# A change to a kernel

A Trainium2 kernel in Tile. Each change is traced through the code before it is run; then its result is given, and at the end why.

## The inputs

From the reference program:

~~~python
kernel_name = 'mk_gnn_ffn_d1_gnn_r8_61dbb5'
~~~

The reference program's inputs, by name, type and shape:

~~~text
x: float32 [1250, 512]
src: int32 [41250]
dst: int32 [41250]
L0_gnn_W1: float32 [128, 512]
L0_gnn_b1: float32 [128]
L0_gnn_W2: float32 [64, 128]
L0_gnn_b2: float32 [64]
L0_gnn_Wd1: float32 [128, 64]
L0_gnn_bd1: float32 [128]
L0_gnn_Wd2: float32 [256, 128]
L0_gnn_bd2: float32 [256]
L0_gnn_Wd3: float32 [512, 256]
L0_gnn_bd3: float32 [512]
L0_ffn_expert_weights: float32 [512, 2]
L0_ffn_expert_indices: int32 [512, 2]
L0_ffn_w1: float32 [8, 512, 256]
L0_ffn_w2: float32 [8, 256, 512]
~~~

## The kernel

This version passes the check below. Parts that the changes do not touch are left out, as marked.

~~~python
from contextlib import ExitStack
import concourse.bass as bass
import concourse.tile as tile
from concourse import mybir
from concourse.masks import make_identity
from concourse._compat import with_exitstack
F32 = mybir.dt.float32
F16 = mybir.dt.float16
BF16 = mybir.dt.bfloat16
U16 = mybir.dt.uint16
I32 = mybir.dt.int32
AF = mybir.ActivationFunctionType
OP = mybir.AluOpType
P = 128
LN_EPS = 1e-5
def kernel_body(tc, *args):
    nc = tc.nc
    with tc.tile_pool(name="flag", bufs=1) as pool:
        flag = pool.tile([1, 1], I32, name="flag")
        sorted_path(tc, flag, *args)
        missed = nc.values_load(flag[0:1, 0:1], min_val=0, max_val=1)
        with tc.If(missed == 1):
            general_path(tc, *args)
GN = 6
SL = 256
WIN = 896
GB = 8
# ... lines 28 to 35 stand in the diff
    tc: tile.TileContext,
    flag: bass.AP,
    x: bass.AP,
    src: bass.AP,
    dst: bass.AP,
    W1T: bass.AP,
# ... lines 42 to 50 left out
    ew: bass.AP,
    ei: bass.AP,
    w1: bass.AP,
    w2: bass.AP,
    out: bass.AP,
):
    nc = tc.nc
    N, D = x.shape
    E = src.shape[0]
    HID = W1T.shape[1]
    LAT = W2T.shape[1]
    D1 = Wd1T.shape[1]
    D2 = Wd2T.shape[1]
    NT = (N + P - 1) // P
    KD = D // P
    K2 = D2 // P
    TOK, TOPK = ew.shape
    TT = TOK // P
    NE, _, FF = w1.shape
    KF = FF // P
    assert HID == P and D1 == P and D == 512 and TOK == 512 and 2 * LAT == P
    NG = (N + GN - 1) // GN
    LASTG = (NG - 1) // SG * SG
    CG = (NG + 1) // 2
# ... lines 75 to 81 stand in the diff
    chunks = [(c, min(512, N - c)) for c in range(0, N, 512)]
# ... lines 83 to 92 stand in the diff
    wring = ctx.enter_context(tc.tile_pool(name="wring", bufs=WAHEAD))
    work = ctx.enter_context(tc.tile_pool(name="work", bufs=2))
    dram = ctx.enter_context(tc.tile_pool(name="dram", bufs=1, space=bass.MemoryType.DRAM))
    held = ctx.enter_context(tc.tile_pool(name="held", bufs=len(chunks), space=bass.MemoryType.PSUM))
    graph_only = ctx.enter_context(ExitStack())
    graph = graph_only.enter_context(tc.tile_pool(name="graph", bufs=1))
    ohp = graph_only.enter_context(tc.tile_pool(name="ohp", bufs=3))
    accs = graph_only.enter_context(tc.tile_pool(name="accs", bufs=2, space=bass.MemoryType.PSUM))
    mixed = graph_only.enter_context(tc.tile_pool(name="mixed", bufs=3, space=bass.MemoryType.PSUM))
    def held_bank(name):
        return held.tile([P, 512], F32, tag="held", name=name)
    def bank(name):
        return mixed.tile([P, 512], F32, tag="mixed", name=name)
    slope = (GN * E) // N
    half = WIN // 2
    last = E - WIN
    win = graph.tile([CG, 2, WIN], I32)
    rest = []
    for c in range(2):
# ... lines 112 to 114 left out
        cuts = sorted({0, lo, hi, inner[-1] + 1, CG})
        for a, b in zip(cuts[:-1], cuts[1:]):
            step = starts[a + 1] - starts[a] if b - a > 1 else 0
            assert all(starts[p] == starts[a] + step * (p - a) for p in range(a, b))
            piece = (
                win[a:b, c, :],
                bass.AP(tensor=dst.tensor, offset=dst.offset + starts[a], ap=[[step, b - a], [1, WIN]]),
# ... lines 122 to 124 left out
            else:
                rest.append(piece)
    for to, of in rest:
        nc.scalar.dma_start(out=to, in_=of)
    xs = big.tile([P, NT, D], F32)
    W1s = const.tile([P, KD, HID], F32)
    SOON = 5
    def load_x(t, q):
        q.dma_start(out=xs[: rows(t), t, :], in_=x[t * P : t * P + rows(t)])
    for t in range(SOON):
# ... lines 135 to 140 stand in the diff
    )
    iota_m = const.tile([P, P], F16)
    nc.gpsimd.iota(
        iota_m, pattern=[[1, P]], base=0, channel_multiplier=0, allow_small_or_imprecise_dtypes=True
    )
    iota_n = const.tile([P, GN, NT], F16)
    nc.gpsimd.iota(
        iota_n,
        pattern=[[TW, GN], [1, NT]],
# ... lines 150 to 157 left out
    nc.vector.tensor_scalar(node0, gi, float(GN), None, op0=OP.mult)
    first = const.tile([CG, 2], F32)
    nc.vector.tensor_scalar(first, gi, float(slope), float(half), op0=OP.mult, op1=OP.subtract)
    nc.vector.tensor_scalar(first, first, 0.0, float(last), op0=OP.max, op1=OP.min)
    lead = const.tile([CG, 2, 2], F32)
    nc.vector.tensor_scalar(lead[:, 0, :], gi, -float(GN), None, op0=OP.mult)
    nc.vector.tensor_scalar(lead[:, 1, :], gi, -float(GN * TW), None, op0=OP.mult)
# ... lines 165 to 168 left out
    eps = const.tile([P, 1], F32)
    nc.vector.memset(eps, LN_EPS)
    warm = const.tile([P, 1], F32)
    nc.scalar.activation(warm, eps, AF.Sqrt)
# ... lines 173 to 181 left out
    h2 = graph.tile([P, NT, LAT], F32)
    if NF < NT:
        edge = rows(NF) // 32 * 32
# ... lines 185 to 190 left out
    lates = [graph.tile([P, SG, NK], F16, name=f"on1_{i}") for i in range(3)]
    for late in lates:
        nc.vector.memset(late, 0.0)
    iota_d = graph.tile([P, 2, HT * CG, GN], F16)
    for c in range(2):
        nc.vector.tensor_copy(
            iota_d[:, c], iota_m[:, :GN].unsqueeze(1).broadcast_to([P, HT * CG, GN])
        )
    nc.vector.memset(iota_d[:, 0, CG:, :LATE], -1.0)
    nc.vector.memset(iota_d[:, 1, CG:LASTG, :LATE], -1.0)
    less = const.tile([CG, 2], F32)
    begin = const.tile([CG, 2], I32)
    sg = graph.tile([CG, 2, SL], I32)
    dg = graph.tile([CG, 2, SL], I32)
    winh = win.bitcast(U16).rearrange("p c (w two) -> p c w two", two=2)
    for c in range(2):
        junk = graph.tile([CG, WIN], F16, tag="junk", name=f"junk{c}")
        nc.vector.tensor_scalar(
# ... lines 209 to 213 left out
            op1=OP.add,
            accum_out=less[:, c : c + 1],
        )
        nc.vector.tensor_scalar(
            begin[:, c : c + 1],
            less[:, c : c + 1],
            first[:, c : c + 1],
            float(E - SL),
            op0=OP.add,
            op1=OP.min,
        )
        for a, to in ((dst, dg), (src, sg)):
            nc.gpsimd.indirect_dma_start(
                out=to[:, c, :],
                out_offset=None,
                in_=a.rearrange("(o e) -> o e", o=1),
                in_offset=bass.IndirectOffsetOnAxis(ap=begin[:, c : c + 1], axis=1),
            )
    PER = 512 // HID
    products = [held_bank(f"ph{j}") for j in range((NT + PER - 1) // PER)]
    def statistics(t):
        r = rows(t)
# ... lines 236 to 240 left out
    def center(t):
        r = rows(t)
        centered[t] = work.tile([P, D], F32, tag="xc", name=f"xc{t}")
# ... lines 244 to 246 left out
    def turned(t):
        r = rows(t)
# ... lines 249 to 251 left out
        pt = bank(f"pt{t}").rearrange("p (k r) -> p k r", k=KD)
        for k in range(KD):
            nc.tensor.transpose(pt[:, k, :r], xc[:r, k * P : (k + 1) * P], ident[:r, :r])
        xTs[t] = work.tile([P, KD, P], F32, tag="xT", name=f"xT{t}")
        nc.scalar.copy(xTs[t][:, :, :r], pt[:, :, :r])
    def product(t):
        r = rows(t)
        xT = xTs.pop(t)
        to = products[t // PER][:r, (t % PER) * HID : (t % PER + 1) * HID]
        for k in range(KD):
            nc.tensor.matmul(to, xT[:, k, :r], W1s[:, k, :], start=(k == 0), stop=(k == KD - 1))
# ... lines 263 to 265 left out
    def keys(c):
# ... lines 267 to 271 left out
        nc.scalar.activation(
            scaled, dg[:, c, :], AF.Identity, bias=lead[:, 1, c : c + 1], scale=float(TW)
# ... lines 274 to 278 left out
    def more_keys(c, key_d, scaled):
        def new(dt, name):
            return graph.tile([CG, SL], dt, tag=name, name=f"{name}{c}")
        hi7 = new(I32, "hi7")
        nc.vector.tensor_single_scalar(hi7, sg[:, c, :], 7, op=OP.logical_shift_right)
        key_m = new(F16, "key_m")
        nc.vector.scalar_tensor_tensor(
            key_m, hi7, float(-P), sg[:, c, :], op0=OP.mult, op1=OP.add
# ... lines 287 to 290 left out
    def turn_keys(c, key_m, key_n, key_d):
        for key, to, name, copy in (
            (key_m, keys_m, "m", nc.scalar.copy),
            (key_n, keys_n, "n", nc.scalar.copy if c else nc.vector.tensor_copy),
            (key_d, keys_d, "d", nc.scalar.copy),
        ):
# ... lines 297 to 306 left out
            if name == "d":
                copy(to[:, c], view.unsqueeze(2).broadcast_to([P, HT * CG, 2]))
            else:
                view = view.rearrange("p (h g) -> p g h", h=HT)
                copy(to[:, c * CG : (c + 1) * CG], view.unsqueeze(3).broadcast_to([P, CG, HT, 4]))
    line = dram.tile([NT * P], F32, name="line")
    drow = big.tile([P, N], F32)
    rrow = win.rearrange("p c w -> p (c w)").bitcast(F32)[0:1, :N]
    ohd = graph.tile([P, HT, 2 * CG, GN], F16)
    def degree_rows(c):
        nc.vector.tensor_tensor(
# ... lines 318 to 321 left out
            .unsqueeze(3)
            .broadcast_to([P, HT, CG, GN // 2, 2]),
            op=OP.is_equal,
        )
    nodes = ohd.rearrange("p h g i -> p h (g i)")
    def degree_sums():
        pd = bank("pd")
        for t in range(NT):
            r = rows(t)
# ... lines 331 to 338 left out
        for r, ts in ((P, slice(0, NF)), (rows(NT - 1), slice(NF, NT))):
            nc.scalar.activation(root[:r, ts], pd[:r, ts], AF.Sqrt, bias=ones[:r])
        for r, ts in ((P, slice(0, NF)), (rows(NT - 1), slice(NF, NT))):
            nc.scalar.copy(deg[:r, ts], pd[:r, ts])
    def degree_row():
        for c, w in chunks:
            pr = bank(f"pr{c}")
# ... lines 346 to 350 left out
    def degree_inverse():
# ... lines 352 to 354 left out
        nc.sync.dma_start(
            out=drow, in_=bass.AP(tensor=line.tensor, offset=line.offset, ap=[[0, P], [1, N]])
# ... lines 357 to 359 left out
    def cut(h, parts, name):
        r, n = h.shape[0], h.free_size()
        low = work.tile([P, 512], F32, tag="low32", name=f"low{name}")[:r, :n]
        low = low.rearrange("p (a b) -> p a b", b=h.shape[2])
        nc.scalar.copy(parts[0], h)
        def middle():
            nc.vector.tensor_sub(low, h, parts[0])
            nc.scalar.copy(parts[1], low)
            cuts.append((slot[0], lambda: nc.vector.tensor_sub(parts[2], low, parts[1])))
        cuts.append((slot[0], middle))
    def cut_on():
        ready = [c for c in cuts if c[0] < slot[0]][:2]
        for c in ready:
# ... lines 373 to 379 left out
    def deviations(a, b):
        nc.scalar.activation(sd[:, a:b], mv[:, a:b, 1], AF.Sqrt, bias=eps)
    def scales(a, b):
        nc.vector.reciprocal(scale[:, a:b], sd[:, a:b])
        nc.vector.scalar_tensor_tensor(
            scale[:, a:b], scale[:, a:b], -1.0, dcol[:, a:b], op0=OP.mult, op1=OP.mult
        )
    def scaled_parts(j):
        ts = range(j * PER, min(NT, (j + 1) * PER))
        for t in ts:
            r = rows(t)
            nc.scalar.mul(
                hs[:r, t, :],
                products[j][:r, (t - ts[0]) * HID : (t - ts[0] + 1) * HID],
                scale[:r, t : t + 1],
            )
        s = slice(ts[0], ts[-1] + 1)
        cut(hs[:, s, :], [q[:, s, :] for q in hp], f"h{j}")
    T = big.tile([P, NT, NG * GN], BF16)
    supers = [(g, min(SG, NG - g)) for g in range(0, NG, SG)]
    def onehot(to, iota, key):
        n = iota.shape[1]
        j = key.shape[1]
        nc.vector.tensor_tensor(
            to.rearrange("p j (a f) -> p j a f", f=4),
            iota.rearrange("p (a f) -> p a f", f=4).unsqueeze(1).broadcast_to([P, j, n // 4, 4]),
            key.unsqueeze(2).broadcast_to([P, j, n // 4, 4]),
            op=OP.is_equal,
        )
    def source_rows(g0, ng):
        om = ohp.tile([P, SG * HT, P], F16, tag="om", name=f"om{g0}")
# ... lines 411 to 413 left out
    def target_rows(g0, ng):
        on0 = ohp.tile([P, SG, NK], F16, tag="on0", name=f"on0_{g0}")
        onehot(on0[:, :ng], iota_n, keys_n[:, g0 : g0 + ng, 0, :])
        on1 = lates[g0 // SG % len(lates)]
        n0 = LATE * NT if g0 < LASTG else 0
        onehot(on1[:, :ng, n0:], iota_n[:, n0:], keys_n[:, g0 : g0 + ng, 1, :])
        return on0, on1
    def count(g0, ng, oh, at):
        om, on0, on1 = oh
        acc = accs.tile([P, 512], F32, tag="acc", name=f"acc{g0}")
        for g in range(ng):
            n0 = g * NK
            nc.tensor.matmul(
                acc[:, n0 : n0 + NK], om[:, (at + g) * HT, :], on0[:, at + g, :], start=True, stop=False
            )
            nc.tensor.matmul(
                acc[:, n0 : n0 + NK],
                om[:, (at + g) * HT + 1, :],
                on1[:, at + g, :],
# ... lines 433 to 435 left out
        nc.scalar.copy(
            T[:, :, g0 * GN : (g0 + ng) * GN],
            acc[:, : ng * NK].rearrange("p (d t) -> p t d", t=NT),
        )
    pieces = []
    def fill(n):
        for _ in range(min(n, len(pieces))):
            pieces.pop(0)()
# ... lines 444 to 450 stand in the diff
        loops = []
        if hi > lo:
            loop = identb[:r, lo - t * P : hi - t * P]
            loops = [(s, m, loop, lo - c, hi - c) for s, m in stationaries]
# ... lines 455 to 461 stand in the diff
                stop=stop and i == len(order) - 1,
            )
    def first_layer(c, w):
        box = {}
        def part(t):
            if t == 0:
                box["ps"] = bank(f"l1_{c}")
                nc.tensor.matmul(
                    box["ps"][:, :w], b1r, rrow[:, c : c + w], start=True, stop=False
                )
            spread(box["ps"], c, w, t, [(q, HID) for q in hp], False, t == NT - 1)
        def finish():
# ... lines 474 to 480 stand in the diff
                nc.tensor.matmul(
                    p2[:r, j : j + LAT], h1T[:, t * P : t * P + r], W2s, start=True, stop=True
                )
            for t in ts:
                r = rows(t)
                j = (t - ts[0]) * LAT
                nc.scalar.mul(h2[:r, t, :], p2[:r, j : j + LAT], dcol2[:r, t : t + 1])
            s = slice(ts[0], ts[-1] + 1)
            cut(h2[:, s, :], [h2hm[:, s, :LAT], h2hm[:, s, LAT:], h2lo[:, s, :]], f"g{c}")
        pieces.extend([lambda t=t: part(t) for t in range(NT)])
        pieces.append(finish)
        pieces.append(second)
    sums = {}
    def second_parts(c, w, ts, thick):
        def part(t):
# ... lines 496 to 517 stand in the diff
    center(1)
    first_keys = keys(0)
    turned(0)
    turned(1)
    product(0)
    product(1)
# ... lines 524 to 533 left out
    W2s = const.tile([P, LAT], F32)
    nc.sync.dma_start(out=W2s, in_=W2T)
    Wd1s = const.tile([P, D1], F32)
    for k in range(2):
        nc.sync.dma_start(out=Wd1s[k * LAT : (k + 1) * LAT, :], in_=Wd1T)
# ... lines 539 to 543 left out
    nc.sync.dma_start(out=b1r, in_=b1.rearrange("(o f) -> o f", o=1))
    b2s = column(b2, LAT, "b2s")
    bd1s = column(bd1, D1, "bd1s")
    bd2s = [column(bd2[k * P : (k + 1) * P], P, f"bd2s{k}") for k in range(K2)]
    nc.sync.dma_start(out=Wd2s, in_=Wd2T)
    nc.sync.dma_start(out=Wd3s, in_=Wd3T.rearrange("(k p) f -> p k f", p=P))
# ... lines 550 to 557 stand in the diff
    bias1 = const.tile([P, 1], F32)
    def latent_bias():
        pb = bank("pb")
        nc.tensor.matmul(pb[:, 0:1], Wd1s[:LAT], b2s, start=True, stop=True)
        nc.scalar.activation(bias1, pb[:, 0:1], AF.Identity, bias=bd1s)
    BL = TT * TOPK
    oh = const.tile([P, BL, NE], F16)
    upto = const.tile([P, BL + 1, NE], F16)
    tri = const.tile([P, P], F16)
    every = const.tile([P, P], F16)
    ids = const.tile([P, BL], F32)
    info = const.tile([P, BL, 5], BF16)
    ranks = const.tile([P, BL, NE], F32)
# ... lines 571 to 581 stand in the diff
        pool.affine_select(
            out=tri,
            in_=tri,
            pattern=[[1, P]],
            compare_op=OP.is_gt,
            fill=0.0,
            base=0,
            channel_multiplier=-1,
        )
        pool.memset(every, 1.0)
        pool.memset(upto[:, 0, :], 0.0)
        pool.iota(
            row, pattern=[[0, 1]], base=0, channel_multiplier=1, allow_small_or_imprecise_dtypes=True
        )
        e = const.tile([P, TT, TOPK], F32, name="e")
        diff = const.tile([P, TT], F32, name="diff")
        share = const.tile([P, TT, TOPK], F32, name="share")
        a = const.tile([P, TT], F32, name="wa")
        b = const.tile([P, TT], F32, name="wb")
        pool.tensor_copy(e, eis)
        pool.tensor_sub(diff, e[:, :, 0], e[:, :, 1])
        pair = ids.rearrange("p (t k) -> p t k", k=TOPK)
# ... lines 604 to 611 stand in the diff
        for k in range(TOPK):
# ... lines 613 to 621 stand in the diff
            )
        run = oh
        for i, step in enumerate((1, 2, 4)):
            to = upto[:, 1:] if step == 4 else const.tile([P, BL, NE], F16, name=f"run{i}")
            pool.tensor_copy(to[:, :step], run[:, :step])
            pool.tensor_add(to[:, step:], run[:, step:], run[:, : BL - step])
            run = to
        base = const.tile([P, BL], F32, name="base")
        pool.iota(
            base,
            pattern=[[P, TT], [0, TOPK]],
            base=-TOK,
# ... lines 634 to 637 left out
        pool.tensor_copy(info[:, :, 1], row.broadcast_to([P, BL]))
        left = share.rearrange("p t k -> p (t k)")
# ... lines 640 to 643 left out
    def router_ranks():
        pr = bank("pr")[:, : BL * NE]
        nc.tensor.matmul(
            pr, every, upto[:, :BL].rearrange("p b e -> p (b e)"), start=True, stop=False
        )
        nc.tensor.matmul(pr, tri, oh.rearrange("p b e -> p (b e)"), start=False, stop=True)
        nc.scalar.copy(ranks, pr.rearrange("p (b e) -> p b e", e=NE))
    def router_places():
        pool.tensor_mul(ranks, ranks, oh)
        n = NE
        while n > 1:
            n //= 2
            pool.tensor_add(ranks[:, :, :n], ranks[:, :, :n], ranks[:, :, n : 2 * n])
        rank = ranks[:, :, 0]
        def new(name):
# ... lines 659 to 675 stand in the diff
        chunks_of = chunk.rearrange("p (t k) -> p t k", k=TOPK)
        pool.tensor_sub(refused[:, BL:], chunks_of[:, :, 0], chunks_of[:, :, 1])
        pool.tensor_single_scalar(refused[:, BL:], refused[:, BL:], 0.0, op=OP.is_equal)
        none = new("none")
        pool.tensor_single_scalar(none, refused[:, :BL], float(ST), op=OP.mult)
        pool.tensor_add(chunk, chunk, none)
        pool.tensor_single_scalar(none[:, :TT], refused[:, BL:], float(2 * ST), op=OP.mult)
        pool.tensor_add(chunks_of[:, :, 1], chunks_of[:, :, 1], none[:, :TT])
        in_chunk = const.tile([P, BL, ST], BF16, name="in_chunk")
        for b in range(BL):
            pool.tensor_scalar(
                at_row[:, b, :], iota_m, at[:, b : b + 1], None, op0=OP.is_equal
            )
            pool.tensor_scalar(
                in_chunk[:, b, :], iota_m[:, :ST], chunk[:, b : b + 1], None, op0=OP.is_equal
            )
        pool.tensor_tensor(
            parts,
            in_chunk.unsqueeze(2).broadcast_to([P, BL, 5, ST]),
            info.unsqueeze(3).broadcast_to([P, BL, 5, ST]),
# ... lines 696 to 723 stand in the diff
    plan = {
        (0, 0): both(product, 3) + [lambda: turn_keys(1, *late_keys)],
        (0, 2): both(statistics, 5),
        (0, 1): both(turned, 4, 5),
        (0, 3): both(statistics, 6) + both(degree_rows, 0, 1),
        (1, 0): both(product, 4) + [degree_sums] + both(turned, 6),
        (1, 2): [degree_inverse] + both(statistics, 7),
        (1, 1): [lambda: deviations(0, SPLIT)] + both(product, 5) + both(turned, 7),
        (1, 3): both(statistics, 8) + [lambda: scales(0, SPLIT), weights],
        (2, 0): both(product, 6) + both(turned, 8) + both(scaled_parts, 0),
        (2, 2): both(statistics, 9),
        (2, 1): [lambda: deviations(SPLIT, NT)] + both(product, 7) + both(turned, 9),
        (2, 3): [lambda: scales(SPLIT, NT)],
        (3, 0): both(product, 8) + both(scaled_parts, 1),
# ... lines 738 to 744 stand in the diff
    for k, (g0, ng) in enumerate(supers):
        om, on0, on1 = made.pop(k)
        for at in range(0, SG, GB):
            if k + 1 < len(supers):
                if at == 0:
                    ahead = (source_rows(*supers[k + 1]),)
                else:
                    made[k + 1] = (*ahead, *target_rows(*supers[k + 1]))
            if at < ng:
                count(g0 + at, min(GB, ng - at), (om, on0, on1), at)
# ... lines 755 to 766 stand in the diff
    def add_last_bias(t):
        r = rows(t)
        nc.vector.tensor_add(xs[:r, t, :], xs[:r, t, :], bd3s[:r])
    for t in range(TT):
        add_last_bias(t)
    begun = done // P
    half = TT + 2
    fill(len(pieces))
    first_layer(done, N - done)
    last = pieces.pop()
    def thick(c, ts):
        return second_parts(*c, ts, thick=True)
    def thin(c, ts):
        return second_parts(*c, ts, thick=False)
    pieces.extend(thick(c0, range(half)) + thin(c0, range(half)))
    pieces.append(last)
    pieces.extend(thick(c0, range(half, begun)) + thin(c0, range(half, begun)))
    pieces.extend(thick(c1, range(begun)))
    while pieces:
        fill(1)
        cut_on()
    while cuts:
        cut_on()
    pieces.extend(thin(c0, range(begun, NT)) + thick(c0, range(begun, NT)))
# ... lines 791 to 798 stand in the diff
    )
    def bank(name):
        return psum.tile([P, 512], F32, tag="ps", name=name)
    z, y1, y2 = {}, {}, {}
    def latent(c, w):
        z[c] = work.tile([P, 512], F32, tag="z", name=f"z{c}")
        nc.vector.tensor_mul(z[c][:, :w], sums[c][:, :w], drow[:, c : c + w])
    def decode1(c, w):
        p1 = bank(f"pd1_{c}")
# ... lines 808 to 810 left out
    def decode2(c, w):
        y2[c] = post.tile([P, K2, 512], F32, tag=f"y2_{c}", name=f"y2_{c}")
        for k in range(K2):
            p2 = bank(f"pd2_{c}_{k}")
# ... lines 815 to 818 left out
    def decode3(c, t):
        r = rows(t)
        p3 = bank(f"pd3_{t}")
# ... lines 822 to 831 left out
    x2 = post.tile([P, TT, D], F32)
    mv2 = post.tile([P, TT, 2], F32)
    sd2 = post.tile([P, TT], F32)
    rs2 = post.tile([P, TT], F32)
    x2d = dram.tile([TOK + 1, D], F32, name="x2d")
    zeros = post.tile([1, D], F32)
    pool.memset(zeros, 0.0)
    nc.sync.dma_start(out=x2d[TOK : TOK + 1, :], in_=zeros)
    xg = {}
    def second_stats(t):
# ... lines 842 to 844 left out
        nc.scalar.activation(sd2[:, t : t + 1], mv2[:, t, 1:2], AF.Sqrt, bias=eps)
    def second_norm(t):
        nc.vector.reciprocal(rs2[:, t : t + 1], sd2[:, t : t + 1])
        nc.vector.tensor_scalar(
# ... lines 849 to 853 left out
            op1=OP.mult,
        )
        nc.sync.dma_start(out=x2d[t * P : (t + 1) * P, :], in_=x2[:, t, :])
    def fetch(j):
        xg[j] = rings.tile([P, D], F32, tag="xg", name=f"xg{j}")
        pool.indirect_dma_start(
            out=xg[j],
            out_offset=None,
            in_=x2d[:],
            in_offset=bass.IndirectOffsetOnAxis(ap=tokens[:, j : j + 1], axis=0),
        )
    xgT = post.tile([P, KD, NE, CAP], F32)
    turns = [0]
    def second_turn(j):
        pt = bank(f"qt{j}").rearrange("p (k r) -> p k r", k=KD)
        for k in range(KD):
            nc.tensor.transpose(pt[:, k, :], xg[j][:, k * P : (k + 1) * P], ident)
# ... lines 871 to 927 stand in the diff
    latent(*c0)
    fill(4)
    pieces.extend(thin(c1, range(begun, NT)) + thick(c1, range(begun, NT)))
    pieces.extend(thick(c2, range(NT - 1)) + thin(c2, range(NT)) + thick(c2, range(NT - 1, NT)))
    fill(begun - 4 + 2 * (NT - begun))
    latent(*c1)
    decode1(*c0)
    for t in range(TT, NT):
        add_last_bias(t)
    fill(NT - 1)
    decode2(*c0)
    fill(len(pieces))
    latent(*c2)
    gelu = const.tile([P, 1], F32, name="gelu")
    for t in range(TT):
        decode3(0, t)
        second_stats(t)
        if t:
# ... lines 946 to 964 stand in the diff
            if fetched:
                fetch(fetched.pop(0))
    turn_next(0)
    covered = const.tile([P, 1], F32, name="covered")
    over = const.tile([P, 1], F32, name="over")
    nc.vector.tensor_reduce(covered, deg, mybir.AxisListType.X, OP.add)
    nc.vector.tensor_reduce(over, refused, mybir.AxisListType.X, OP.add)
    nc.vector.tensor_sub(covered, covered, over)
    turn_next(1)
    hidden(0)
# ... lines 975 to 992 stand in the diff
    tc: tile.TileContext,
    x: bass.AP,
    src: bass.AP,
    dst: bass.AP,
    W1T: bass.AP,
    b1: bass.AP,
# ... lines 999 to 1006 left out
    ew: bass.AP,
    ei: bass.AP,
    w1: bass.AP,
    w2: bass.AP,
    out: bass.AP,
):
    nc = tc.nc
    N, D = x.shape
    E = src.shape[0]
    HID = W1T.shape[1]
    LAT = W2T.shape[1]
    D1 = Wd1T.shape[1]
    D2 = Wd2T.shape[1]
    NT = (N + P - 1) // P
    NPAD = NT * P
    KD = D // P
    K2 = D2 // P
    TOK, TOPK = ew.shape
    TT = TOK // P
    NE, _, FF = w1.shape
    KF = FF // P
    assert HID == P and D1 == P and D == 512 and TOK == 512
    def rows(t):
        return min(P, N - t * P)
    chunks = [(c, min(512, N - c)) for c in range(0, N, 512)]
    NB = 3
    WB = (N + NB - 1) // NB
    blocks = [(b * WB, min(WB, N - b * WB)) for b in range(NB)]
    WAHEAD = 3
    const = ctx.enter_context(tc.tile_pool(name="gconst", bufs=1))
    big = ctx.enter_context(tc.tile_pool(name="gbig", bufs=1))
    wring = ctx.enter_context(tc.tile_pool(name="gwring", bufs=WAHEAD))
    ohp = ctx.enter_context(tc.tile_pool(name="gohp", bufs=2))
    work = ctx.enter_context(tc.tile_pool(name="gwork", bufs=2))
    psum = ctx.enter_context(tc.tile_pool(name="gpsum", bufs=8, space=bass.MemoryType.PSUM))
    def bank(name):
        return psum.tile([P, 512], F32, tag="ps", name=name)
# ... lines 1044 to 1047 left out
    edges_i = const.tile([P, 2, EC], I32)
    nc.vector.memset(edges_i, -1)
    for k, (a, q) in enumerate(((src, nc.sync), (dst, nc.scalar))):
# ... lines 1051 to 1069 left out
    eps = const.tile([P, 1], F32)
    nc.vector.memset(eps, LN_EPS)
    edges = const.tile([P, 2, EC], F32)
    nc.vector.tensor_copy(edges, edges_i)
    xs = big.tile([P, NT, D], F32)
    NF = N // P
    nc.sync.dma_start(out=xs[:, :NF, :], in_=x[: NF * P].rearrange("(t p) d -> p t d", p=P))
    if NF < NT:
        nc.sync.dma_start(out=xs[: rows(NF), NF, :], in_=x[NF * P :])
    W1s = const.tile([P, KD, HID], F32)
    nc.scalar.dma_start(out=W1s, in_=W1T.rearrange("(k p) f -> p k f", p=P))
    W2s = const.tile([P, LAT], F32)
    nc.scalar.dma_start(out=W2s, in_=W2T)
    Wd1s = const.tile([LAT, D1], F32)
# ... lines 1084 to 1086 left out
    Wd3s = const.tile([P, K2, D], F32)
# ... lines 1088 to 1093 left out
    b2s = column(b2, LAT, "b2s")
    bd1s = column(bd1, D1, "bd1s")
    bd2s = [column(bd2[k * P : (k + 1) * P], P, f"bd2s{k}") for k in range(K2)]
    bd3s = const.tile([P, D], F32)
    nc.scalar.dma_start(
        out=bd3s, in_=bass.AP(tensor=bd3.tensor, offset=bd3.offset, ap=[[0, P], [1, D]])
    )
    ews = const.tile([P, TT, TOPK], F32)
    nc.scalar.dma_start(out=ews, in_=ew.rearrange("(t p) k -> p t k", p=P))
    eis = const.tile([P, TT, TOPK], I32)
    nc.scalar.dma_start(out=eis, in_=ei.rearrange("(t p) k -> p t k", p=P))
    expert_w = {}
    def load_expert(e):
        if e < NE:
            a = wring.tile([P, KD, FF], F32, tag="w1", name=f"w1_{e}")
            nc.sync.dma_start(out=a, in_=w1[e].rearrange("(k p) f -> p k f", p=P))
            b = wring.tile([P, KF, D], F32, tag="w2", name=f"w2_{e}")
            nc.sync.dma_start(out=b, in_=w2[e].rearrange("(k p) f -> p k f", p=P))
            expert_w[e] = (a, b)
    for e in range(WAHEAD):
        load_expert(e)
    def normalised(t, r, name):
# ... lines 1116 to 1120 left out
        nc.scalar.activation(sd[:r], mv[:r, 1:2], AF.Sqrt, bias=eps[:r])
        rs = work.tile([P, 1], F32, tag="rs", name=f"{name}rs{t}")
        nc.vector.reciprocal(rs[:r], sd[:r])
        xn = work.tile([P, D], F32, tag="xn", name=f"{name}xn{t}")
        nc.vector.tensor_scalar(
            xn[:r], xs[:r, t, :], mv[:r, 0:1], rs[:r], op0=OP.subtract, op1=OP.mult
        )
        return xn
    def transposed(xn, r, to, name):
        pt = bank(name).rearrange("p (k r) -> p k r", k=KD)
        for k in range(KD):
            nc.tensor.transpose(pt[:, k, :r], xn[:r, k * P : (k + 1) * P], ident[:r, :r])
        nc.scalar.copy(to, pt[:, :, :r])
    hs = big.tile([P, NT, HID], F32)
    def first_product(t):
        r = rows(t)
# ... lines 1137 to 1189 left out
    def spread(h, m, c, w, name):
        ps = bank(name)
        for t in range(NT):
            r = rows(t)
            nc.tensor.matmul(
                ps[:m, :w], h[:r, t, :m], T[:r, t, c : c + w], start=(t == 0), stop=(t == NT - 1)
            )
        u = work.tile([P, 512], F32, tag="u", name=f"u{name}")
        nc.vector.tensor_mul(u[:m, :w], ps[:m, :w], drow[:m, c : c + w])
        return u
# ... lines 1200 to 1264 left out
    def expert(e):
        hT = work.tile([P, KF, TOK], F32, tag="hT", name=f"hT{e}")
# ... lines 1267 to 1278 left out
    def combine(e, hT):
        for t in range(TT):
            py = bank(f"ey{e}_{t}")
# ... lines 1282 to 1298 left out
    hT = expert(0)
    for e in range(NE):
# ... lines 1301 to 1303 left out
        hT = ahead
# ... lines 1305 to 1311 left out
def kernel(**inputs):
# ... lines 1313 to 1319 left out
    for name in _INS:
# ... lines 1321 to 1323 left out
        args.append(
            nc.dram_tensor(f"in_{name}_dram", a.shape, _mybir.dt.from_np(a.dtype), kind="ExternalInput").ap()
        )
    shape = _np.shape(inputs["x"])
    args.append(nc.dram_tensor("out_dram", shape, _mybir.dt.float32, kind="ExternalOutput").ap())
# ... lines 1329 to 1332 left out
~~~

## The check

Each version is built for the chip and then run in the instruction-level simulator with its race detector on. The run must end, and the outputs must be finite and agree with the reference within bounds. A version can fail by a data race, a semaphore race, a deadlock, NaN or inf, wrong values, a read of memory that it has not written, or a refusal by the build. The simulator fills memory that was never written with NaN and refuses most reads of bytes that still belong to an earlier tile. Tile gives a tile its slot at its first write; tiles of one tag take their slots in the order in which the code first writes them, while other ready work may be reordered; a deadlock over slots is found when the kernel is built. The race detector takes semaphore waits and drains, with what follows from them, as order. Queue order serves between TensorE's matmuls and transposes, except in the row-tile case below; on another engine it does not order a compute instruction's write after an earlier compute instruction's read, whatever the distance. It also counts as data races, when nothing orders them, two engines on one PSUM bank and 32-partition quadrant, reads included; two matmuls from different row tiles of one tiling mode into one bank and quadrant; and two Pool instructions in which different Q7 cores both read or both write the same 16 partitions, the cores being counted from each operand's start partition. A wait on an engine's compute instruction covers its earlier compute instructions. Most reads of SBUF or PSUM bytes last written under another tensor's name are refused, padding included.

## Change 1, to the kernel above

~~~diff
--- before.py
+++ after.py
@@ -28,8 +28,9 @@
 SG = 16
 LATE = 2
 TW = 16
-DBL = 384
 CAP = 160
+SHARED = ((0, 1, 2, 3), (4, 5, 6), (7,))
+LAYER = (4, 8, 10, 12)
 @with_exitstack
 def sorted_path(
     ctx: ExitStack,
@@ -75,7 +76,7 @@
     NK = GN * NT
     HT = SL // P
     assert HT == 2 and CG <= P and NT <= TW and GB * NK <= 512
-    assert LATE * NT % 4 == 0 and NK % 4 == 0 and DBL % P == 0 and DBL % (SG * GN) == 0
+    assert LATE * NT % 4 == 0 and NK % 4 == 0
     def rows(t):
         return min(P, N - t * P)
     NF = N // P
@@ -83,10 +84,10 @@
     WAHEAD = 3
     MORE = 2
     REST = CAP - P
-    BAT = P // REST
-    ST = NE + NE // BAT
-    SLOTS = ST * P
-    assert TOPK == 2 and P % REST == 0 and NE % BAT == 0 and KF * CAP <= 512
+    ST = NE + len(SHARED)
+    share_of = {e: b for b, es in enumerate(SHARED) for e in es}
+    assert TOPK == 2 and REST == 32 and KF * CAP <= 512
+    assert sorted(share_of) == list(range(NE)) and all(len(es) * REST <= P for es in SHARED)
     ctx.enter_context(tc.manual_schedule())
     const = ctx.enter_context(tc.tile_pool(name="const", bufs=1))
     big = ctx.enter_context(tc.tile_pool(name="big", bufs=1))
@@ -135,6 +136,10 @@
         load_x(t, nc.sync)
         if t == 0:
             nc.sync.dma_start(out=W1s, in_=W1T.rearrange("(k p) f -> p k f", p=P))
+    ews = const.tile([P, TT, TOPK], F32)
+    eis = const.tile([P, TT, TOPK], I32)
+    nc.sync.dma_start(out=eis, in_=ei.rearrange("(t p) k -> p t k", p=P))
+    nc.sync.dma_start(out=ews, in_=ew.rearrange("(t p) k -> p t k", p=P))
     gi = const.tile([CG, 2], F32)
     nc.gpsimd.iota(
         gi, pattern=[[CG, 2]], base=0, channel_multiplier=1, allow_small_or_imprecise_dtypes=True
@@ -444,7 +449,7 @@
     h1T = graph.tile([P, N], F32)
     h2hm = big.tile([P, NT, 2 * LAT], BF16)
     h2lo = big.tile([P, NT, LAT], BF16)
-    def spread(ps, c, w, t, stationaries, start, stop):
+    def spread(ps, c, w, t, stationaries, start, stop, row0=0):
         r = rows(t)
         lo, hi = max(c, t * P), min(c + w, t * P + r)
         whole = [(s, m, T[:r, t, c : c + w], 0, w) for s, m in stationaries]
@@ -455,7 +460,7 @@
         order = whole + loops if start else loops + whole[::-1]
         for i, (s, m, moving, a, b) in enumerate(order):
             nc.tensor.matmul(
-                ps[:m, a:b],
+                ps[row0 : row0 + m, a:b],
                 s[:r, t, :m],
                 moving,
                 start=start and i == 0,
@@ -474,7 +479,7 @@
             nc.scalar.activation(h1T[:, c : c + w], box["ps"][:, :w], AF.Relu)
         def second():
             p2 = bank(f"p2_{c}")
-            ts = range(c // P, (c + w + P - 1) // P)
+            ts = range(c // P, NT if c + w == N else (c + w) // P)
             for t in ts:
                 r = rows(t)
                 j = (t - ts[0]) * LAT
@@ -496,22 +501,26 @@
             if t == 0 and thick:
                 sums[c] = held_bank(f"l2_{c}")
             pair = (h2hm, 2 * LAT) if thick else (h2lo, LAT)
-            spread(sums[c], c, w, t, [pair], t == 0 and thick, t == NT - 1 and thick)
+            row0 = 0 if thick else t % 2 * LAT
+            spread(sums[c], c, w, t, [pair], t == 0 and thick, t == NT - 1 and thick, row0)
         return [lambda t=t: part(t) for t in ts]
     Wd2s = const.tile([P, D2], F32)
     Wd3s = const.tile([P, K2, D], F32)
     bd3s = const.tile([P, D], F32)
-    ews = const.tile([P, TT, TOPK], F32)
-    eis = const.tile([P, TT, TOPK], I32)
-    expert_w = {}
+    first_w, second_w = {}, {}
+    def ring_of(e):
+        return wring if e % (WAHEAD + MORE) < WAHEAD else wpost
+    def load_first(e):
+        if e < NE:
+            first_w[e] = ring_of(e).tile([P, KD, FF], F32, tag="w1", name=f"w1_{e}")
+            nc.sync.dma_start(out=first_w[e], in_=w1[e].rearrange("(k p) f -> p k f", p=P))
+    def load_second(e):
+        if e < NE:
+            second_w[e] = ring_of(e).tile([P, KF, D], F32, tag="w2", name=f"w2_{e}")
+            nc.sync.dma_start(out=second_w[e], in_=w2[e].rearrange("(k p) f -> p k f", p=P))
     def load_expert(e):
-        if e < NE:
-            ring = wring if e % (WAHEAD + MORE) < WAHEAD else wpost
-            a = ring.tile([P, KD, FF], F32, tag="w1", name=f"w1_{e}")
-            nc.sync.dma_start(out=a, in_=w1[e].rearrange("(k p) f -> p k f", p=P))
-            b = ring.tile([P, KF, D], F32, tag="w2", name=f"w2_{e}")
-            nc.sync.dma_start(out=b, in_=w2[e].rearrange("(k p) f -> p k f", p=P))
-            expert_w[e] = (a, b)
+        load_first(e)
+        load_second(e)
     statistics(0)
     center(0)
     statistics(1)
@@ -550,8 +559,6 @@
     nc.sync.dma_start(
         out=bd3s, in_=bass.AP(tensor=bd3.tensor, offset=bd3.offset, ap=[[0, P], [1, D]])
     )
-    nc.sync.dma_start(out=ews, in_=ew.rearrange("(t p) k -> p t k", p=P))
-    nc.sync.dma_start(out=eis, in_=ei.rearrange("(t p) k -> p t k", p=P))
     def weights():
         for e in range(WAHEAD):
             load_expert(e)
@@ -571,11 +578,11 @@
     refused = const.tile([P, BL + TT], F32)
     at_row = graph.tile([P, BL, P], BF16)
     parts = const.tile([P, BL, 5, ST], BF16)
-    lists = const.tile([P, 5, ST], F32)
+    lists = const.tile([P, 5, TOPK, ST], F32)
     row = const.tile([P, 1], F32)
     tokens = const.tile([P, ST], I32)
-    targets = const.tile([P, ST], I32)
-    wslot = const.tile([P, ST], F32)
+    targets = const.tile([P, TOPK, ST], I32)
+    wslot = const.tile([P, TOPK, ST], F32)
     pool = nc.gpsimd
     def router_pairs():
         pool.memset(tri, 1.0)
@@ -604,8 +611,6 @@
         pool.tensor_single_scalar(a, diff, 0.0, op=OP.max)
         pool.tensor_sub(pair[:, :, 0], e[:, :, 0], a)
         pool.tensor_add(pair[:, :, 1], e[:, :, 1], a)
-        pool.tensor_scalar(a, diff, 0.0, -float(2 * NE), op0=OP.is_equal, op1=OP.mult)
-        pool.tensor_add(pair[:, :, 0], pair[:, :, 0], a)
         def chosen(to, w, op):
             pool.tensor_single_scalar(to, diff, 0.0, op=op)
             pool.tensor_mul(to, to, w)
@@ -613,9 +618,18 @@
             chosen(a, ews[:, :, k], OP.is_lt)
             chosen(b, ews[:, :, 1 - k], OP.is_gt)
             pool.tensor_add(share[:, :, k], a, b)
-        pool.tensor_add(b, ews[:, :, 0], ews[:, :, 1])
-        chosen(a, b, OP.is_equal)
-        pool.tensor_add(share[:, :, 1], share[:, :, 1], a)
+        total = const.tile([P, TT], F32, name="total")
+        twice = const.tile([P, TOPK, TT], F32, name="twice")
+        pool.tensor_add(total, ews[:, :, 0], ews[:, :, 1])
+        pool.tensor_single_scalar(a, diff, 0.0, op=OP.is_equal)
+        pool.tensor_single_scalar(b, e[:, :, 0], float(NE - 1), op=OP.is_equal)
+        pool.tensor_mul(twice[:, 1, :], a, b)
+        pool.tensor_sub(twice[:, 0, :], a, twice[:, 1, :])
+        for k in range(TOPK):
+            pool.tensor_mul(a, twice[:, k, :], total)
+            pool.tensor_add(share[:, :, k], share[:, :, k], a)
+            pool.tensor_single_scalar(a, twice[:, 1 - k, :], -float(2 * NE), op=OP.mult)
+            pool.tensor_add(pair[:, :, k], pair[:, :, k], a)
         for b in range(BL):
             pool.tensor_scalar(
                 oh[:, b, :], iota_m[:, :NE], ids[:, b : b + 1], None, op0=OP.is_equal
@@ -659,17 +673,19 @@
             return const.tile([P, BL], F32, name=name)
         beyond, batch, chunk, at = new("beyond"), new("batch"), new("chunk"), new("at")
         pool.tensor_single_scalar(beyond, rank, float(P), op=OP.is_ge)
-        pool.tensor_single_scalar(batch, ids, float(BAT), op=OP.is_ge)
-        for b in range(2, NE // BAT):
-            pool.tensor_single_scalar(chunk, ids, float(b * BAT), op=OP.is_ge)
-            pool.tensor_add(batch, batch, chunk)
-        pool.tensor_single_scalar(chunk, batch, float(NE), op=OP.add)
-        pool.tensor_sub(chunk, chunk, ids)
+        pool.tensor_single_scalar(chunk, ids, -1.0, op=OP.mult)
+        pool.tensor_scalar(at, ids, float(REST), -float(P), op0=OP.mult, op1=OP.add)
+        for b in range(1, len(SHARED)):
+            e0 = SHARED[b][0]
+            pool.tensor_single_scalar(batch, ids, float(e0), op=OP.is_ge)
+            pool.tensor_add(chunk, chunk, batch)
+            pool.tensor_single_scalar(
+                batch, batch, float(REST * (SHARED[b - 1][0] - e0)), op=OP.mult
+            )
+            pool.tensor_add(at, at, batch)
+        pool.tensor_single_scalar(chunk, chunk, float(NE), op=OP.add)
         pool.tensor_mul(chunk, chunk, beyond)
         pool.tensor_add(chunk, chunk, ids)
-        pool.tensor_single_scalar(at, batch, -float(BAT), op=OP.mult)
-        pool.tensor_add(at, at, ids)
-        pool.tensor_scalar(at, at, float(REST), -float(P), op0=OP.mult, op1=OP.add)
         pool.tensor_mul(at, at, beyond)
         pool.tensor_add(at, at, rank)
         pool.tensor_single_scalar(refused[:, :BL], rank, float(CAP), op=OP.is_ge)
@@ -696,28 +712,35 @@
             op=OP.mult,
         )
     def router_lists():
-        pl = bank("pl")[:, : 5 * ST]
-        for b in range(BL):
-            nc.tensor.matmul(
-                pl,
-                at_row[:, b, :],
-                parts[:, b].rearrange("p c j -> p (c j)"),
-                start=(b == 0),
-                stop=(b == BL - 1),
-            )
-        nc.scalar.copy(lists, pl.rearrange("p (c j) -> p c j", j=ST))
+        pl = bank("pl")
+        n = 5 * ST
+        for k in range(TOPK):
+            for t in range(TT):
+                b = t * TOPK + k
+                nc.tensor.matmul(
+                    pl[:, k * n : (k + 1) * n],
+                    at_row[:, b, :],
+                    parts[:, b].rearrange("p c j -> p (c j)"),
+                    start=(t == 0),
+                    stop=(t == TT - 1),
+                )
+        nc.scalar.copy(
+            lists, pl[:, : TOPK * n].rearrange("p (k c j) -> p c k j", k=TOPK, j=ST)
+        )
     def router_tokens():
-        token, other = lists[:, 0, :], lists[:, 1, :]
+        token, other = lists[:, 0], lists[:, 1]
         pool.tensor_add(token, token, other)
-        pool.tensor_scalar(token, token, float(TOK), 0.0, op0=OP.add, op1=OP.max)
-        pool.tensor_single_scalar(token, token, float(TOK), op=OP.min)
-        pool.tensor_copy(tokens, token)
+        pool.tensor_single_scalar(token, token, float(TOK), op=OP.add)
+        pool.tensor_add(other[:, 0], token[:, 0], token[:, 1])
+        pool.tensor_scalar(other[:, 0], other[:, 0], -float(TOK), 0.0, op0=OP.add, op1=OP.max)
+        pool.tensor_single_scalar(other[:, 0], other[:, 0], float(TOK), op=OP.min)
+        pool.tensor_copy(tokens, other[:, 0])
         pool.tensor_single_scalar(other, token, float(TOK), op=OP.is_equal)
-        pool.tensor_mul(other, other, row.broadcast_to([P, ST]))
+        pool.tensor_mul(other, other, row.unsqueeze(2).broadcast_to([P, TOPK, ST]))
         pool.tensor_add(other, other, token)
         pool.tensor_copy(targets, other)
-        pool.tensor_add(wslot, lists[:, 4, :], lists[:, 3, :])
-        pool.tensor_add(wslot, wslot, lists[:, 2, :])
+        pool.tensor_add(wslot, lists[:, 4], lists[:, 3])
+        pool.tensor_add(wslot, wslot, lists[:, 2])
     def both(f, *ts):
         return [lambda t=t: f(t) for t in ts]
     SPLIT = PER * (NT // PER)
@@ -738,7 +761,7 @@
         (3, 1): both(product, 9) + both(scaled_parts, 2) + [degree_row],
     }
     router_pairs()
-    plan[(4, 1)] = [router_ranks, router_places]
+    plan[(2, 0)] = plan[(2, 0)] + [router_ranks, router_places]
     plan[(5, 1)] = [latent_bias]
     plan[(11, 1)] = [router_lists, router_tokens]
     done = 0
@@ -755,12 +778,12 @@
             for step in plan.get((k, at // GB), ()):
                 step()
             cut_on()
-            if k > 3:
-                fill(3 if k < 8 else 4)
+            if k >= LAYER[0]:
+                fill(3 if k < LAYER[1] else 4)
             for step in plan.get((k, 2 + at // GB), ()):
                 step()
         ready = min(N, (g0 + ng) * GN)
-        if ready - done >= DBL and ready < N:
+        if k + 1 in LAYER:
             first_layer(done, ready - done)
             done = ready
     c0, c1, c2 = chunks
@@ -791,8 +814,10 @@
     fill(len(pieces))
     graph_only.close()
     XG = 5
+    YB = 7
     post = ctx.enter_context(tc.tile_pool(name="post", bufs=1, reuse_waits="tile"))
     rings = ctx.enter_context(tc.tile_pool(name="rings", bufs=XG, reuse_waits="tile"))
+    ybufs = ctx.enter_context(tc.tile_pool(name="ybufs", bufs=YB, reuse_waits="tile"))
     wpost = ctx.enter_context(tc.tile_pool(name="wpost", bufs=MORE, reuse_waits="tile"))
     psum = ctx.enter_context(
         tc.tile_pool(name="psum", bufs=5, space=bass.MemoryType.PSUM, reuse_waits="tile")
@@ -871,57 +896,73 @@
         if j < NE:
             to = xgT[:, :, j, :P]
         else:
-            b = j - NE
-            to = xgT[:, :, b * BAT : (b + 1) * BAT, P:]
-            pt = pt.rearrange("p k (e r) -> p k e r", e=BAT)
+            es = SHARED[j - NE]
+            to = xgT[:, :, es[0] : es[0] + len(es), P:]
+            pt = pt[:, :, : len(es) * REST].rearrange("p k (e r) -> p k e r", r=REST)
         (nc.scalar.copy if turns[0] % 2 else nc.vector.tensor_copy)(to, pt)
         turns[0] += 1
     hT = {}
     def hidden(e):
-        hT[e] = post.tile([P, KF, CAP], F32, tag=f"hT{e % (BAT + 1)}", name=f"hT{e}")
+        hT[e] = post.tile([P, KF, CAP], F32, tag=f"hT{e % 5}", name=f"hT{e}")
         ph = held_bank(f"eh{e}")[:, : KF * CAP].rearrange("p (f s) -> p f s", f=KF)
         for f in range(KF):
             for k in range(KD):
                 nc.tensor.matmul(
                     ph[:, f, :],
-                    expert_w[e][0][:, k, f * P : (f + 1) * P],
+                    first_w[e][:, k, f * P : (f + 1) * P],
                     xgT[:, k, e, :],
                     start=(k == 0),
                     stop=(k == KD - 1),
                 )
         nc.scalar.activation(hT[e], ph, AF.Gelu)
-    def deliver(j, py):
-        y = rings.tile([P, D], F32, tag="y", name=f"y{j}")
-        cut_at = D // 2
-        nc.scalar.mul(y[:, cut_at:], py[:, cut_at:], wslot[:, j : j + 1])
-        nc.vector.tensor_scalar(y[:, :cut_at], py[:, :cut_at], wslot[:, j : j + 1], None, op0=OP.mult)
-        pool.indirect_dma_start(
+    def results(j):
+        es = (j,) if j < NE else SHARED[j - NE]
+        py = bank(f"ey{j}")
+        for f in range(KF):
+            for i, e in enumerate(es):
+                a, b, to = (0, P, py) if j < NE else (P, CAP, py[i * REST : (i + 1) * REST])
+                nc.tensor.matmul(
+                    to, hT[e][:, f, a:b], second_w[e][:, f, :], start=(f == 0), stop=(f == KF - 1)
+                )
+        n = P if j < NE else len(es) * REST
+        kinds = [k for k in range(TOPK) if es != ((NE - 1,), (0,))[k]]
+        y = {}
+        for k in kinds:
+            y[k] = ybufs.tile([P, D], F32, tag="y", name=f"y{j}_{k}")
+            if k:
+                nc.vector.tensor_scalar(
+                    y[k][:n], py[:n], wslot[:n, k, j : j + 1], None, op0=OP.mult
+                )
+            else:
+                nc.scalar.mul(y[k][:n], py[:n], wslot[:n, k, j : j + 1])
+        ready[j] = (es, n, y)
+    ready = {}
+    delivered = []
+    between = post.tile([1, 1], F32)
+    def deliver(k, j):
+        es, n, y = ready[j]
+        pool.memset(between, 0.0)
+        ins = pool.indirect_dma_start(
             out=out[:, :],
-            out_offset=bass.IndirectOffsetOnAxis(ap=targets[:, j : j + 1], axis=0),
-            in_=y,
+            out_offset=bass.IndirectOffsetOnAxis(ap=targets[:n, k, j : j + 1], axis=0),
+            in_=y[k][:n],
             in_offset=None,
             compute_op=OP.add,
-        )
-    def results(e):
-        py = bank(f"ey{e}")
-        for f in range(KF):
-            nc.tensor.matmul(
-                py, hT[e][:, f, :P], expert_w[e][1][:, f, :], start=(f == 0), stop=(f == KF - 1)
-            )
-        deliver(e, py)
-    def further_results(b):
-        py = bank(f"er{b}")
-        for f in range(KF):
-            for i in range(BAT):
-                e = b * BAT + i
-                nc.tensor.matmul(
-                    py[i * REST : (i + 1) * REST],
-                    hT[e][:, f, P:],
-                    expert_w[e][1][:, f, :],
-                    start=(f == 0),
-                    stop=(f == KF - 1),
-                )
-        deliver(NE + b, py)
+        ).ins
+        for k0, j0, es0, ins0 in delivered:
+            low, high = (es, es0) if k < k0 else (es0, es)
+            if k != k0 and j != j0 and low[0] < high[-1]:
+                order(ins, ins0)
+            else:
+                tc.declare_no_dep(ins, ins0, reason="rows of different tokens")
+        delivered.append((k, j, es, ins))
+    def order(ins, ins0):
+        tc.add_manual_dep(
+            ins,
+            ins0.name,
+            mybir.DependencyInfo(mybir.DependencyClass.Sync, mybir.DependencyReason.DATA),
+            reason="rows of a token in both",
+        )
     for e in range(WAHEAD, WAHEAD + MORE):
         load_expert(e)
     pieces.extend(thin(c1, range(begun)))
@@ -946,19 +987,19 @@
             second_norm(t - 1)
         if t == TT - 2:
             decode1(*c1)
-    nc.scalar.activation(gelu, eps, AF.Gelu)
     second_norm(TT - 1)
-    queue = [j for b in range(NE // BAT) for j in (b * BAT, NE + b, *range(b * BAT + 1, (b + 1) * BAT))]
+    queue = [j for b, es in enumerate(SHARED) for j in (es[0], NE + b, *es[1:])]
     fetched, made_up = list(queue), list(queue)
     for _ in range(XG):
         fetch(fetched.pop(0))
     decode1(*c2)
     decode2(*c1)
     decode2(*c2)
+    nc.scalar.activation(gelu, eps, AF.Gelu)
     for t in range(TT, NT):
         decode3(c1[0] if t < 2 * TT else c2[0], t)
     def turn_next(e):
-        need = {e, NE + e // BAT}
+        need = {e, NE + share_of[e]}
         while need & set(made_up):
             j = made_up.pop(0)
             second_turn(j)
@@ -975,18 +1016,28 @@
     pc = bank("pc")
     nc.tensor.matmul(pc[0:1, 0:1], covered, ones, start=True, stop=True)
     nc.vector.tensor_scalar(flag, pc[0:1, 0:1], float(E), None, op0=OP.not_equal)
-    for e in range(NE):
-        if e + 2 < NE:
-            turn_next(e + 2)
+    def first(e):
         if e + 1 < NE:
-            hidden(e + 1)
-        last_of_batch = e % BAT == BAT - 1
-        if last_of_batch and e == NE - 1:
-            further_results(e // BAT)
-        results(e)
-        if last_of_batch and e < NE - 1:
-            further_results(e // BAT)
-        load_expert(e + WAHEAD + MORE)
+            turn_next(e + 1)
+        if e:
+            hidden(e)
+            load_first(e + WAHEAD + MORE)
+    load_first(WAHEAD + MORE)
+    steps = (
+        "f1 s0 L0 f2 s1 L1 H1 f3 s2 L2 s3 s8 L8 H8 L3 H3 H2 f4 f5 s4 L4 H4 f6 s5 L5 s9 L9 s6 L6 H9 H5 f7"
+        " H6 s10 H10 s7 H7"
+    )
+    for step in steps.split():
+        what, j = step[0], int(step[1:])
+        if what == "f":
+            first(j)
+        elif what == "s":
+            results(j)
+            if j == NE:
+                for e in range(WAHEAD + MORE, NE):
+                    load_second(e)
+        else:
+            deliver("LH".index(what), j)
 @with_exitstack
 def general_path(
     ctx: ExitStack,
~~~

### Trace

1. The hunks, in order.
- Constants: `DBL` goes; `SHARED` and `LAYER` arrive; `ST` becomes `NE + 3`.
- The loads of `ews` and `eis` move ahead of `gi`.
- `spread` gains `row0`; thin parts write `sums[c]` at partition `t % 2 * LAT`.
- `second` rounds `ts` down.
- `load_expert` splits into `load_first` and `load_second` (tags `w1`, `w2` in `wring`, `wpost`).
- `lists`, `targets`, `wslot` gain a `TOPK` axis; Pool router arithmetic is rewritten.
- `router_lists` runs two groups in bank `pl`.
- `router_ranks` and `router_places` move to slot (2, 0); `first_layer` fires on `LAYER`.
- New pool `ybufs`, `YB = 7`.
- `results` merges both result paths; `deliver` adds `between`, `declare_no_dep` and `order`.
- The expert loop becomes the `steps` string.

2. Sizes. `SHARED` gives NE = 8, ST = 11, REST = 32; LAT = 64, TT = 4, BL = 8. `product` runs to 9, so NT = 10; three chunks give N > 1152. `pl` holds 2 × 55 = 110 columns. Each k group opens with `start=(t == 0)` and ends before the next opens; the Trainium skill, "PSUM — Partial Sum Buffer", says such a start clears bits and keeps data, so the copy reads both groups intact.

3. `row0`. Does a thin part add onto set bits? `thick` at t = 0 has `start` and writes all 128 partitions, and it precedes `thin` for c0 and c1 in `pieces`; for c2 `thick(c2, range(NT - 1))` comes first. At odd t the thin part adds into partitions 64..127. `Wd1s` holds `Wd1T` in both halves, so the halves are summed in the decode. The operands still start at partition 0, so only the column tile changes, not the row tile. The sum is preserved.

4. `LAYER`. With SG × GN = 96 nodes per k, `first_layer` fires after k = 3, 7, 9, 11: (0, 384), (384, 384), (768, 192), (960, 192), then the tail from 1152. `ts` gives 0..2, 3..5, `range(6, 7)`, `range(7, 9)`, `range(9, 10)`. Tile 7 needs `h1T` columns 896..1023: 896..959 come from the third `finish`, the rest from the fourth, both before the fourth `second`. Every tile is covered once. `begun` = 9. Each layer adds 12 pieces; k = 4..7 drains 24 and k = 8, 9 drains 16, so the queue keeps pace. `rrow` and `hp` are begun at (3, 1), as before the first fill at k = 4.

5. Weight rings. e = 0..2 and 5..7 use `wring`, 3 and 4 use `wpost`. `load_first(5)` follows `hidden(0)`, f1 loads w1_6 after `hidden(1)`, f2 loads w1_7 after `hidden(2)`. `load_second(5..7)` follows s8, the last reader of `second_w[0..3]`. `hT` tags run mod 5: hT5 at f5 follows s8, hT6 and hT7 reuse hT1 and hT2, also done at s8. No slot is asked for before its reader is traced.

6. `ybufs`, seven slots. `kinds` drops k = 1 for `(0,)` and k = 0 for `(7,)`. Live count: s0 1, L0 0; s1 2, then 0; s2 2, L2 1; s3 3; s8 5, then H2 0; s4 2, 0; s5 2, L5 1; s9 3, L9 2; s6 4, L6 3, H9, H5 1; H6 0; s10 and s7 one each. The peak is 5. No slot deadlock. `ybufs` adds two 2 KiB slots over the old five; the total cannot be formed.

7. Routing. The low id sits at k = 0. For a doubled expert below 7, `twice[:, 0]` puts the total on k = 0 and pushes `pair[:, :, 1]` to id − 16; for expert 7 the roles swap. That matches `kinds`. `at` for e = 5: 160 − 128 − 128 + rank, row 32 + (rank − 128); for e = 7: 224 − 128 − 128 − 96, row rank − 128. `chunk` = 8 + batch. For `tokens`, an occupied slot gives tok + 512 − 512 and an empty one gives 512, the zero row.

8. Empty rows of `targets`. `other = token + (token == TOK) * row` sends an empty slot to row 512 + p of `out`. With the `TOPK` axis, a slot filled as k = 0 is empty as k = 1, with `wslot` 0, so every delivery adds zeros to rows 512..639. Are two deliveries then free to touch those rows together? L8 and H8 have `j == j0`, and get `tc.declare_no_dep(ins, ins0, reason="rows of different tokens")`. A slot p empty in both kinds targets row 512 + p in both. With about 128 pairs per expert, chunk 8 holds only overflow ranks and is mostly empty, so the overlap is near certain. Both are accumulating DMAs, a read and a write of the same DRAM bytes. The Trainium skill, "DMA: Bandwidth & Descriptors", says the same queue does not order two DMAs and that an accumulate beside another access needs the earlier semaphore. The removed `deliver` had no `declare_no_dep`, so Tile ordered them all.

9. Does `pool.memset(between, 0.0)` supply that wait? It touches only `between`; it waits on the earlier memset, not on any DMA. L0 and L1 share k, so they are also declared independent; y1_0 is a fresh slot, so no release wait joins them. They collide where both experts leave slot p empty or high at k = 0. L1 and H1 share no empty row if expert 1 has 128 pairs or more. H8 has no ordering edge to L8, and its edges to L0, L1 and L2 cover earlier DMAs only. The added values are zero, so numbers survive, but the accesses are unordered.

10. PSUM reads in `results`. ScalarE (k = 0) and VectorE (k = 1) read the whole of `py`; no `declare_no_dep` touches them, and Tile serialises two engines on one bank within a tensor. Batch 9 writes and reads 96 partitions, batch 10 reads 32; `xgT[:, :, 7, P:]` is written by `second_turn(10)` at f6, before `hidden(7)`.

11. Real tokens. A token with low in es and high in es0 needs `low[0] < high[-1]`, which the `order` branch covers. For `j == j0` in a shared chunk, `refused` catches a token twice in one chunk. These close.

12. Names. `ready = {}` rebinds the loop integer after its last use; `order` inside `spread` is local. Lines 357 to 359 and 822 to 831, with the first write of `out`, are left out.

13. Weighing. Build, slots and values close in steps 2 to 7. The fault that remains is step 8: scatter-adds declared independent that both read and write filler rows 512 + p of `out`, with no semaphore between them. It depends on data only through empty slots, which are plentiful. The run is expected to stop on a data race, at L0/L1 or by L8/H8 at the latest.

Verdict before the run: it fails with a data race (chance of passing: 33 in 100).

### Result

The version failed with a data race.

~~~text
RaceCondition: Single-core race (core 0)
READ(out_dram) without proper synchronization with prior op WRITE(out_dram) that updates DMASW7_49 to 32, but this READ only waited on DMASW7_49 >= 16. Both are SDMA packets (numbered per (queue, engine) ring, over the whole run, in the order their producers registered them): prior is packet #15 on SWDGE queue 0 (qPoolDynamic) engine 10; current is packet #16 on SWDGE queue 0 (qPoolDynamic) engine 10: same ring (engine 10), but no packet from #15 up to (not including) #16 carries DMB, and a bit on the later packet itself orders nothing before it. Remedy: DMB on the earlier packet (or one betwe [cut]
Prior Instruction I-1855 :  PL DMACopy wait:S[Activation_49]>=131 out=[dt.float32@out_dram_set:[[512, 1250], [1, 512]]] in=[dt.float32@y1_0_1848_set:[[512, 128], [1, 512]], dt.int32@targets_344_set+1:[[22, 128], [1, 1]], R[Pool_last_index_1853]] queue=qPoolDynamic mode=Copy oob_is_err=True cce_op=AluOpType.add single_packet=False ant_dge_precooked=False  update:S[DMASW7_49]+=16
Current Instruction I-1859 :  PL DMACopy wait:S[DVE_49]>=167 out=[dt.float32@out_dram_set:[[512, 1250], [1, 512]]] in=[dt.float32@y1_1_1850_set:[[512, 128], [1, 512]], dt.int32@targets_344_set+12:[[22, 128], [1, 1]], R[Pool_last_index_1857]] queue=qPoolDynamic mode=Copy oob_is_err=True cce_op=AluOpType.add single_packet=False ant_dge_precooked=False  update:S[DMASW0_49]+=16
~~~

## Trying a fix

Step 8's fault, at the pair L1/H1 of step 9: I-1855 reads `targets` +1 (k = 0, j = 1), I-1859 +12 (k = 1). Both are likely empty in a slot p, hitting row 512 + p. H1 waited for 16 on DMASW7_49, not 32. The remedy text is cut.

~~~diff
--- before.py
+++ after.py
@@ -32,4 +32,8 @@
 SHARED = ((0, 1, 2, 3), (4, 5, 6), (7,))
 LAYER = (4, 8, 10, 12)
+STEPS = (
+    "f1 s0 L0 f2 s1 L1 H1 f3 s2 L2 s3 s8 L8 H8 L3 H3 H2 f4 f5 s4 L4 H4 f6 s5 L5 s9 L9 s6 L6 H9 H5 f7"
+    " H6 s10 H10 s7 H7"
+)
 @with_exitstack
 def sorted_path(
@@ -584,4 +588,10 @@
     targets = const.tile([P, TOPK, ST], I32)
     wslot = const.tile([P, TOPK, ST], F32)
+    spares = (N - TOK) // P
+    assert spares > 0
+    spare_of = {
+        ("LH".index(s[0]), int(s[1:])): n % spares
+        for n, s in enumerate([s for s in STEPS.split() if s[0] in "LH"])
+    }
     pool = nc.gpsimd
     def router_pairs():
@@ -737,9 +747,16 @@
         pool.tensor_copy(tokens, other[:, 0])
         pool.tensor_single_scalar(other, token, float(TOK), op=OP.is_equal)
-        pool.tensor_mul(other, other, row.unsqueeze(2).broadcast_to([P, TOPK, ST]))
+        pool.tensor_add(wslot, lists[:, 4], lists[:, 3])
+        pool.tensor_add(wslot, wslot, lists[:, 2])
+        spare = lists[:, 2]
+        pool.tensor_copy(spare, row.unsqueeze(2).broadcast_to([P, TOPK, ST]))
+        for (k, j), s in spare_of.items():
+            if s:
+                pool.tensor_single_scalar(
+                    spare[:, k, j : j + 1], spare[:, k, j : j + 1], float(s * P), op=OP.add
+                )
+        pool.tensor_mul(other, other, spare)
         pool.tensor_add(other, other, token)
         pool.tensor_copy(targets, other)
-        pool.tensor_add(wslot, lists[:, 4], lists[:, 3])
-        pool.tensor_add(wslot, wslot, lists[:, 2])
     def both(f, *ts):
         return [lambda t=t: f(t) for t in ts]
@@ -952,5 +969,6 @@
         for k0, j0, es0, ins0 in delivered:
             low, high = (es, es0) if k < k0 else (es0, es)
-            if k != k0 and j != j0 and low[0] < high[-1]:
+            same_spare = spare_of[k, j] == spare_of[k0, j0]
+            if same_spare or (k != k0 and j != j0 and low[0] < high[-1]):
                 order(ins, ins0)
             else:
@@ -1024,9 +1042,5 @@
             load_first(e + WAHEAD + MORE)
     load_first(WAHEAD + MORE)
-    steps = (
-        "f1 s0 L0 f2 s1 L1 H1 f3 s2 L2 s3 s8 L8 H8 L3 H3 H2 f4 f5 s4 L4 H4 f6 s5 L5 s9 L9 s6 L6 H9 H5 f7"
-        " H6 s10 H10 s7 H7"
-    )
-    for step in steps.split():
+    for step in STEPS.split():
         what, j = step[0], int(step[1:])
         if what == "f":
~~~

Empty slots now go to one of five 128-row blocks in 512..1151, inside the 1250 rows, dealt in delivery order. Deliveries of one block get an `order` edge; deliveries of different blocks share no filler row, and real rows stay below 512. `spare` reuses `lists[:, 2]` after `wslot` has read it, so no space is added. Left are a second race later among the deliveries and the untried edges of `order`. Chance of passing: 75 in 100.

The patched version passed the check.

The pass confirms that separate filler rows, with an edge between deliveries of one block, remove the reported race; the patched version was not run on a chip. The patch cures the fault and leaves deliveries of different blocks as they were. It gives up any overlap of same-block pairs that were declared independent. The row blocks and the added edges were not tested apart. No further place to mend shows in the printed code.

## Why change 1 failed

The Trainium skill, "DMA: Bandwidth & Descriptors", gives the rule: a DMA that reads bytes that an earlier DMA writes is not ordered by sharing its queue; the order that a kernel author has is a wait on the earlier DMA's completion semaphore. Within one ring a later packet's write does come after an earlier packet's read, but its read, as here, is not ordered after an earlier write. `L1` and `H1` have `j == j0`, so `deliver` declared them independent, and no edge made `H1` wait for `L1`. The original kernel had the same filler line, but no `declare_no_dep`, so Tile ordered its deliveries.

On a chip a lost accumulate here would be a lost zero, since `wslot` is 0 for empty slots; only the checker objects (not run).

The trace in hindsight. Step 8 decided it. The pair met was `L1`/`H1`, which step 13 did not name, though it precedes the `L8`/`H8` bound. Step 9 cleared that pair only "if expert 1 has 128 pairs or more"; the shared filler rows mean it had fewer.

Step 2 is false in "three chunks give N > 1152": three chunks give N > 1024, NT = 10 gives N > 1152, and the message shows 1250.

Step 4 is false for `hp`: `scaled_parts(0)` stands in slot (2, 0) and `scaled_parts(1)` in (3, 0), and each begins to write `hp`; only the last part stands in (3, 1). All three come before the first fill at k = 4.

Step 10 is too wide in saying that both engines read the whole of `py`: the reads stop at row `n`, `s0` has the ScalarE read alone, and `s7` and `s10` have the VectorE read alone.

Step 6 left the space total open; the build accepted it. Step 9 guessed what the `between` memset waits on, and step 12 placed the first write of `out` in left-out lines. The pairs `L0`/`L1` and `L8`/`H8` are declared independent in the same way, and the patched version parts their filler rows too. `L0`/`L1`, the first candidate of step 13, comes earlier and was not reported, so it may have shared no row. Step 8 is too wide in "every delivery adds zeros": expert 0 is always the low id, so 128 pairs there leave `L0` no filler.

To carry over. When indirect accumulating DMAs are declared independent, list every row their indices can take, filler rows for empty slots included. Accumulating DMAs that may be in flight together need disjoint rows, or an order between them, such as a wait on the earlier one's completion semaphore.
